# A change to a kernel

A Trainium2 kernel in raw Bass. Each change is traced through the code before it is run; then its result is given, and at the end why.

## The inputs

From the reference program:

~~~python
kernel_name = 'mk_gnn_preln_d1_gnn_r8_6732b0'
~~~

The reference program's inputs, by name, type and shape:

~~~text
x: float32 [12500, 256]
src: int32 [212500]
dst: int32 [212500]
edge_attr_128: float32 [212500, 128]
node_vec1: float32 [12500, 1]
node_vec1_n2: float32 [12500, 1]
L0_gnn_z_in: float32 [512, 256]
L0_gnn_z_out: float32 [512, 256]
L0_gnn_W_cent: float32 [1, 256]
L0_gnn_b_cent: float32 [256]
L0_gnn_W_vor: float32 [1, 256]
L0_gnn_b_vor: float32 [256]
L0_gnn_W_sum: float32 [128, 256]
L0_gnn_b_sum: float32 [256]
~~~

## The kernel

This version passes the check below. Parts that the changes do not touch are left out, as marked.

~~~python
from contextlib import ExitStack
import concourse.bass as bass
from concourse import mybir
ALU = mybir.AluOpType
ACT = mybir.ActivationFunctionType
F32 = mybir.dt.float32
BF16 = mybir.dt.bfloat16
F16 = mybir.dt.float16
I32 = mybir.dt.int32
P = 128
TABLES = 0
QUAD = 4
LOAD_TILES = 5
EDGE_SLOTS = 6
NODE_P = 125
# ... lines 16 to 22 left out
ROW_GROUP = 4
PAIR_ROWS = P * ROW_GROUP
PAIR_SLOTS = 4
STAGE = 2
TABLE_SLOTS = 3
LATE_SLOTS = 14
INDEX_RING = 8
HOT_RING = 3
LOAD_AHEAD = 4
# ... lines 32 to 40 stand in the diff
    E, F = edge.shape
    DEG = z_in.shape[0]
    KZ = DEG // P
    FULL = E // P
    REST = E - FULL * P
    NT = FULL + (REST > 0)
    NQ = -(-NT // QUAD)
    NW = N // NODE_P
    SW = SORT_WINDOWS
    HALVES = NW // SW
    LOC = HALVES * NODE_P
    ROW = F + 1
    NTP = NQ * QUAD
    NLOAD = FULL // LOAD_TILES
    assert N == NW * NODE_P and NODE_P <= P and NW <= P and F == P and NW == HALVES * SW and HALVES == 2 and LOC <= 256
    assert NT % QUAD == 1 and REST > 0 and FULL % LOAD_TILES == 0 and DEG % P == 0
    assert NW % X_WINDOWS == 0 and DEG <= 2048 and sum(SEGMENT_QUADS) == NQ and SW * QUAD <= 512
# ... lines 58 to 68 left out
    sums = nc.dram_tensor("sums", (P, piece0[NS], LOC), F32).ap()
    def tiles(q):
        return range(min(QUAD, NT - q * QUAD))
    def scattered(slot, n):
        return sum(1 for c in range(min(n, FULL)) if c // LOAD_TILES % EDGE_SLOTS == slot)
    key_chunks = [(0, 0, HEAD), (0, HEAD, NTP // 2), (0, NTP // 2, NT), (1, 0, NTP // 2), (1, NTP // 2, NT)]
# ... lines 75 to 94 stand in the diff
    for i in range(SRC_KEYS, KEYS):
        put(quad0[1] + i - SRC_KEYS, ("keys", i, 0))
    for s in range(1, NS):
        put(quad0[s] - 4, ("starts", s, 0))
# ... lines 99 to 104 stand in the diff
            put(q, todo["totals"].pop(0)[1])
        left = [x for x in todo["piece"] if x[0] < s]
        if q >= quad0[s] + LAG and left:
            for _ in range(min(-(-len(left) // max(1, quad0[s + 1] - 4 - q)), len(left))):
                put(q, todo["piece"].pop(0)[1])
        if q >= STATS0 and todo["stats"]:
            put(q, todo["stats"].pop(0)[1])
        while q >= KEYS1 and todo["main"]:
            kind, i = todo["main"][0][1][0], todo["main"][0][0]
            if kind == "z" and todo["stats"]:
# ... lines 115 to 121 stand in the diff
                break
    assert not todo["totals"] and not todo["stats"]
    after = [x[1] for x in todo["piece"]] + [x[1] for x in todo["main"]]
    early = [(s, w) for s in range(2) for w in range(SW)]
    late = [(s, w) for w in range(SW) for s in range(2, NS)]
    tables_in = early + late
    store_start = list(range(0, SW, STORE_WINDOWS)) + [SW]
    with ExitStack() as ctx:
        def sb(name, shape, dt=F32):
            return ctx.enter_context(nc.sbuf_tensor(name, shape, dt))
        def sem(name):
            return ctx.enter_context(nc.semaphore(name))
        base = sb("base", [P, NW, D])
        work = base[:, :, :].rearrange("p a b -> p (a b)")
        src_i = work[:, 0:NT].bitcast(I32)
        dst_i = work[:, NTP:NTP + NT].bitcast(I32)
        edge_ring = sb("edge_ring", [P, EDGE_SLOTS, LOAD_TILES, ROW])
        late_ring = edge_ring[:, :, :, :].rearrange("p a b f -> p (a b f)")[:, 0:LATE_SLOTS * LOC].rearrange(
            "p (a n) -> p a n", n=LOC)
        edge_last = sb("edge_last", [P, ROW])
        key_f = sb("key_f", [P, NTP])
# ... lines 143 to 160 stand in the diff
        ident_h = sb("ident_h", [P, P], F16)
        before_b = sb("before_b", [P, P], BF16)
        after_b = sb("after_b", [P, P], BF16)
        unmark_b = sb("unmark_b", [P, P], BF16)
        ones_b = sb("ones_b", [P, P], BF16)
        ones_f = sb("ones_f", [P, P])
        mark_col = sb("mark_col", [P, 1])
        iota_n = sb("iota_n", [P, LOC])
# ... lines 169 to 178 left out
        lists = sb("lists", [P, 5, SW])
# ... lines 180 to 187 left out
        piece_ring = sb("piece_ring", [P, PAIR_SLOTS, ROW_GROUP, ROW])
        hot_n = sb("hot_n", [P, 2, ROW_GROUP, LOC])
        carry = sb("carry", [P, 2, P])
        stage = sb("stage", [P, 2, STAGE, LOC])
        table_ring = sb("table_ring", [P, TABLE_SLOTS, LOC])
        bins = sb("bins", [P, KZ])
        vec_cols = sb("vec_cols", [P, 2, NW])
        rows_b = sb("rows_b", [P, 5, D])
        w_sb = sb("w_sb", [P, D])
        stats = sb("stats", [P, 2, 6])
# ... lines 198 to 204 stand in the diff
        bank = [ctx.enter_context(nc.psum_tensor(f"bank{i}", [P, 512], F32)) for i in range(8)]
# ... lines 206 to 213 stand in the diff
        s_dst_in = sem("s_dst_in")
        s_const_in = sem("s_const_in")
        s_z_in = sem("s_z_in")
        s_fill_out = sem("s_fill_out")
        s_edge = [sem(f"s_edge{i}") for i in range(EDGE_SLOTS)]
        s_edge_last = sem("s_edge_last")
        s_x = [sem(f"s_x{i}") for i in range(NW // X_WINDOWS)]
# ... lines 221 to 224 left out
        s_table_in = [sem(f"s_table_in{i}") for i in range(TABLE_SLOTS)]
        s_late_in = [sem(f"s_late_in{i}") for i in range(LATE_SLOTS)]
# ... lines 227 to 243 left out
        s_pos = sem("s_pos")
# ... lines 245 to 247 left out
        s_hot_n = sem("s_hot_n")
        s_piece = sem("s_piece")
        s_carry = sem("s_carry")
        s_staged = sem("s_staged")
        s_hot = sem("s_hot")
        s_count = sem("s_count")
        s_mean = sem("s_mean")
# ... lines 255 to 261 stand in the diff
        s_pre = sem("s_pre")
        s_norm = sem("s_norm")
        s_gate = sem("s_gate")
        s_node = sem("s_node")
        s_y = sem("s_y")
        s_added = sem("s_added")
        def by_partition(ap):
            return ap.rearrange("(p w) d -> p w d", w=NW)
        def wait_scattered(eng, n):
            for slot in range(EDGE_SLOTS):
                if scattered(slot, n):
                    eng.wait_ge(s_scatter[slot], 16 * scattered(slot, n))
            if n > FULL:
                eng.wait_ge(s_scatter_last, 16)
        def wait_sums(eng, n):
            stores = -(-n // STAGE)
            for b in range(2):
                if (stores + 1 - b) // 2:
                    eng.wait_ge(s_sum_out[b], 16 * ((stores + 1 - b) // 2))
        def table_at(j):
            if j < NE:
                return table_ring[:, j % TABLE_SLOTS, :], s_table_in[j % TABLE_SLOTS], 16 * (j // TABLE_SLOTS + 1)
            slot, turn = (j - NE) % LATE_SLOTS, (j - NE) // LATE_SLOTS
            return late_ring[:, slot, :], s_late_in[slot], 16 * (turn + 1)
        def load_table(eng, j):
            s, w = tables_in[j]
# ... lines 288 to 304 stand in the diff
            sp.dma_start(src_i[:, 0:FULL], src[0:FULL * P].rearrange("(p t) -> p t", p=P)).then_inc(s_src_in, 16)
            def load_edges(g):
                if g >= EDGE_SLOTS:
                    sp.wait_ge(s_scatter[g % EDGE_SLOTS], 16 * LOAD_TILES * (g // EDGE_SLOTS))
                sp.dma_start(edge_ring[:, g % EDGE_SLOTS, :, 0:F],
# ... lines 310 to 312 left out
            sp.dma_start(dst_i[:, 0:FULL], dst[0:FULL * P].rearrange("(p t) -> p t", p=P)).then_inc(s_dst_in, 16)
            for g in range(1, EDGE_SLOTS):
                load_edges(g)
            sp.wait_ge(s_cleared, 1)
            sp.dma_start(edge_last[0:REST, 0:F], edge[FULL * P:E, :]).then_inc(s_edge_last, 16)
            for s in range(NS):
                sp.dma_start(area[s][edges_in[s]:edges_in[s] + PAIR_ROWS, :].rearrange("(p k) f -> p (k f)", p=P),
                             fill).then_inc(s_fill_out, 16)
            for k, v in enumerate((cent, vor)):
                sp.dma_start(vec_cols[0:NODE_P, k, :], v.rearrange("(p w) o -> p (w o)", w=NW)).then_inc(s_const_in, 16)
            for k, v in enumerate((w_cent, w_vor, b_cent, b_vor, b_sum)):
                row = v if k < 2 else v.rearrange("(o d) -> o d", o=1)
                sp.dma_start(rows_b[:, k, :], row[0].partition_broadcast(P)).then_inc(s_const_in, 16)
            sp.dma_start(w_sb[:, :], w_sum).then_inc(s_const_in, 16)
# ... lines 327 to 333 stand in the diff
                for p0, p1 in ((0, WIDE_P), (WIDE_P, NODE_P)):
                    sp.dma_start(base[p0:p1, w0:w1, :], by_partition(x)[p0:p1, w0:w1, :]).then_inc(s_x[i], 16)
            def load_piece(s, c):
                n = piece0[s] + c
                if c == 0:
                    sp.wait_ge(s_fill_out, 16 * NS)
                    wait_scattered(sp, min(quad0[s + 1] * QUAD, NT))
                    sp.wait_ge(s_lists, s + 1)
                if n >= PAIR_SLOTS:
                    sp.wait_ge(s_piece, n - PAIR_SLOTS + 1)
                row = sp.value_load(row_i[32 * (s % 2):32 * (s % 2) + 1, c:c + 1], min_val=0, max_val=edges_in[s])
                sp.dma_start(piece_ring[:, n % PAIR_SLOTS, :, :].rearrange("p k f -> p (k f)"),
                             area[s][bass.ds(row, PAIR_ROWS), :].rearrange("(p k) f -> p (k f)", k=ROW_GROUP)
                             ).then_inc(s_piece_in[n % PAIR_SLOTS], 16)
            X0 = quad0[1] + 4
            for q in range(NQ):
# ... lines 350 to 352 left out
                if X0 <= q < X0 + 2 * len(s_x) and (q - X0) % 2 == 0:
                    if q == X0:
                        sp.wait_ge(s_keys, KEYS)
                    x_windows((q - X0) // 2)
                for what, s, i in side[q] + (after if q == NQ - 1 else []):
                    if what == "z":
# ... lines 359 to 370 stand in the diff
            sp.wait_ge(s_out, 16 * 4 * (len(store_start) - 1))
        @block.gpsimd
        def _(pool):
            g = nc.gpsimd
            g.iota(pid[:, :], pattern=[[0, 1]], base=0, channel_multiplier=1,
                   allow_small_or_imprecise_dtypes=True).then_inc(s_made, 1)
            g.iota(iota_n[:, :], pattern=[[1, LOC]], base=0, channel_multiplier=0,
                   allow_small_or_imprecise_dtypes=True).then_inc(s_made, 1)
            g.iota(iota_w[:, :, :, :], pattern=[[1, SW], [0, 2 * QUAD]], base=0, channel_multiplier=0,
                   allow_small_or_imprecise_dtypes=True).then_inc(s_made, 1)
            g.iota(iota_c[:, :], pattern=[[1, CMAX]], base=0, channel_multiplier=0,
                   allow_small_or_imprecise_dtypes=True).then_inc(s_made, 1)
            g.iota(iota_loc[:, :, :, :], pattern=[[1, LOC], [0, 2 * QUAD]], base=0, channel_multiplier=0,
                   allow_small_or_imprecise_dtypes=True).then_inc(s_made, 1)
            g.iota(bins[:, :], pattern=[[P, KZ]], base=0, channel_multiplier=1,
                   allow_small_or_imprecise_dtypes=True).then_inc(s_made, 1)
            for q in range(NQ):
                pool.wait_ge(s_index, q + 1)
                for t in tiles(q):
# ... lines 390 to 392 left out
                    if c < FULL:
                        load, slot, at = c // LOAD_TILES, c // LOAD_TILES % EDGE_SLOTS, c % LOAD_TILES
                        if at == 0:
                            pool.wait_ge(s_row_key, load + 1)
                        g.indirect_dma_start(rows, bass.IndirectOffsetOnAxis(index, 0), edge_ring[:, slot, at, :],
# ... lines 398 to 402 left out
            for j in range(NE, len(tables_in)):
                if tables_in[j][0] < NS - 1:
                    load_table(pool, j)
        @block.vector
        def _(dve):
            v = nc.vector
            chained = [0]
            def mark(ins):
                chained[0] += 1
                ins.then_inc(s_chain, 1)
                return chained[0]
            def need(count):
                dve.wait_ge(s_chain, count)
            def link(ins):
                need(mark(ins))
            link(v.memset(fill, -1.0))
            v.memset(src_i[:, FULL:NT], 0)
            v.memset(dst_i[:, FULL:NT], 0)
            v.memset(edge_last[:, :], 0.0)
            v.memset(halves[:, :, NT:NTP], -1.0)
            v.memset(src_w[:, NT:NTP], -1.0)
            v.memset(key_f[:, NT:NTP], 0.0)
            v.memset(mark_col[:, :], -MARK)
            v.memset(ones_b[:, :], 1.0).then_inc(s_cleared, 1)
            link(v.memset(ones_f[:, :], 1.0))
            dve.wait_ge(s_made, 2)
            v.tensor_scalar(ident[:, :], iota_n[:, 0:P], pid[:, :], None, ALU.is_equal)
            v.tensor_scalar(ident_h[:, :], iota_n[:, 0:P], pid[:, :], None, ALU.is_equal)
            v.tensor_scalar(unmark_b[:, :], iota_n[:, 0:P], pid[:, :], -MARK, ALU.is_equal, ALU.mult)
            v.tensor_scalar(after_b[:, :], iota_n[:, 0:P], pid[:, :], None, ALU.is_le)
            link(v.tensor_scalar(junk[:, :, :].rearrange("p t n -> p (t n)")[:, 0:P], iota_n[:, 0:P], pid[:, :], MARK,
                                 ALU.is_equal, ALU.mult))
# ... lines 435 to 440 stand in the diff
                k, c0, c1 = key_chunks[i]
                whole = (src_i, dst_i)[k][:, c0:c1]
                quot, rest, over = (work[:, (2 + j) * NTP + c0:(2 + j) * NTP + c1] for j in range(3))
                work_i = work[:, 5 * NTP + c0:5 * NTP + c1].bitcast(I32)
                dve.wait_ge((s_src_in, s_dst_in)[k], 32)
                link(v.tensor_scalar(rest, whole, -(NW - 1) / 2, 1.0 / NW, ALU.add, ALU.mult))
                link(v.tensor_copy(work_i, rest))
                link(v.tensor_copy(quot, work_i))
                link(v.scalar_tensor_tensor(out=rest, in0=quot, scalar=-float(NW), in1=whole, op0=ALU.mult, op1=ALU.add))
                link(v.tensor_scalar(over, rest, float(NW), None, ALU.is_ge))
                link(v.tensor_tensor(quot, quot, over, ALU.add))
                link(v.scalar_tensor_tensor(out=rest, in0=over, scalar=-float(NW), in1=rest, op0=ALU.mult, op1=ALU.add))
                link(v.tensor_scalar(over, rest, float(SW), None, ALU.is_ge))
                link(v.scalar_tensor_tensor(out=rest, in0=over, scalar=-float(SW), in1=rest, op0=ALU.mult, op1=ALU.add))
                link(v.scalar_tensor_tensor(out=quot, in0=over, scalar=float(NODE_P), in1=quot, op0=ALU.mult, op1=ALU.add))
                if k == 0:
                    v.scalar_tensor_tensor(out=key_f[:, c0:c1], in0=rest, scalar=256.0, in1=quot,
                                           op0=ALU.mult, op1=ALU.add)
                full = min(c1, FULL) - c0
                for to in (halves[:, 2 + k, :], src_w[:, :])[0:2 - k]:
                    v.tensor_copy(to[:, c0:c0 + full], rest[:, 0:full])
                    if c1 > FULL:
                        v.tensor_scalar(to[:, FULL:NT], rest[:, full:full + 1], valid[:, 0:1], valid[:, 1:2],
                                        ALU.mult, ALU.add)
                v.tensor_copy(halves[:, k, c0:c1], quot).then_inc(s_keys, 1)
                dve.wait_ge(s_keys, i + 1)
            def hot_tiles(to, h):
                return v.tensor_tensor(to, src_w[:, h * QUAD:(h + 1) * QUAD].unsqueeze(1).to_broadcast([P, SW, QUAD]),
                                       iota_w[:, :, 0, :], ALU.is_equal)
            def totals(h):
# ... lines 471 to 473 left out
            def starts(s):
# ... lines 475 to 480 left out
                v.tensor_tensor(start_of[:, s % 2, :], upto[:, 0:SW * QUAD], counts[:, 0:SW * QUAD], ALU.subtract).then_inc(s_starts, 1)
                dve.wait_ge(s_starts, s + 1)
            def make_lists(s):
# ... lines 484 to 487 left out
                many, ends, begins, origin, change = (lists[:, i, :] for i in range(5))
                link(v.scalar_tensor_tensor(out=n_int[:, 0, :], in0=end, scalar=PAIR_ROWS - 1.0, in1=first,
                                            op0=ALU.add, op1=ALU.subtract))
                link(v.tensor_scalar(n_int[:, 1, :], n_int[:, 0, :], -PAIR_ROWS, None, ALU.bitwise_and))
                link(v.tensor_scalar(many, n_int[:, 1, :], 1.0 / PAIR_ROWS, 1.0, ALU.mult, ALU.max))
                link(v.tensor_tensor_scan(ends, ones_f[:, 0:1].to_broadcast([P, SW]), many, 0.0, ALU.mult, ALU.add))
                link(v.tensor_tensor(begins, ends, many, ALU.subtract))
                link(v.scalar_tensor_tensor(out=origin, in0=begins, scalar=-float(PAIR_ROWS), in1=first,
                                            op0=ALU.mult, op1=ALU.add))
                v.tensor_copy(change[:, 0:1], origin[:, 0:1])
                v.tensor_scalar(last_i[:, s, 0:SW - 1], ends[:, 0:SW - 1], piece0[s] - 1.0, None, ALU.add)
                v.memset(last_i[:, s, SW - 1:SW], piece0[s] + C - 1)
                v.tensor_tensor(change[:, 1:SW], origin[:, 1:SW], origin[:, 0:SW - 1], ALU.subtract).then_inc(s_list_row, 1)
                dve.wait_ge(s_list_col, s + 1)
                link(v.tensor_copy(cols[0:SW, :], ps_total[0:SW, 0:2]))
                v.tensor_scalar(step[0:SW, 0:C], iota_c[0:SW, 0:C], cols[0:SW, 0:1], None, ALU.is_ge).then_inc(s_step, 1)
                dve.wait_ge(s_first_row, s + 1)
                link(v.scalar_tensor_tensor(out=row_f[:, 0:C], in0=iota_c[:, 0:C], scalar=float(PAIR_ROWS),
                                            in1=ps_total[:, 0:C], op0=ALU.mult, op1=ALU.add))
                if s >= 2:
                    dve.wait_ge(s_staged, piece0[s - 1])
                at = slice(32 * b, 32 * b + 1)
                v.tensor_scalar(row_i[at, 0:C], row_f[at, 0:C], float(edges_in[s]), None, ALU.min).then_inc(s_first_taken, 1)
                dve.wait_ge(s_window_of, s + 1)
                v.memset(same[:, b, 0:1], 0.0)
                link(v.tensor_scalar(wkey[:, b, 0:C], ps_total[:, 0:C], -1.0, 256.0, ALU.add, ALU.mult))
                v.tensor_tensor(same[:, b, 1:C], wkey[:, b, 1:C], wkey[:, b, 0:C - 1], ALU.is_equal).then_inc(s_lists, 1)
                dve.wait_ge(s_lists, s + 1)
            def piece(s, c):
                n = piece0[s] + c
                if c == 0:
                    dve.wait_ge(s_lists, s + 1)
                dve.wait_ge(s_piece_in[n % PAIR_SLOTS], 16 * (n // PAIR_SLOTS + 1))
# ... lines 521 to 527 stand in the diff
            def hist(h):
                if h >= 2:
                    dve.wait_ge(s_count, h - 1)
                n, c = len(tiles(h)), h * QUAD
                for hot, iota, k, bins_ in ((hot_loc, iota_loc, 0, LOC), (hot_win, iota_w, 2, SW)):
                    last = v.tensor_tensor(hot[:, h % 2, :, :, 0:n],
                                           halves[:, k:k + 2, c:c + n].unsqueeze(1).to_broadcast([P, bins_, 2, n]),
                                           iota[:, :, :, 0:n], ALU.is_equal)
                last.then_inc(s_hot, 1)
            def stat(w):
# ... lines 538 to 540 left out
                    dve.wait_ge(s_mean, w - 1)
                link(v.bn_stats(stats[0:NODE_P, w % 2, :], base[0:NODE_P, w, :]))
                v.bn_aggr(meanvar[0:NODE_P, w, :], stats[0:NODE_P, w % 2, :]).then_inc(s_mean, 1)
                if w == NW - 1:
                    dve.wait_ge(s_mean, NW)
# ... lines 546 to 557 stand in the diff
                dve.wait_ge(s_root, 1)
# ... lines 559 to 567 stand in the diff
                if w >= 2:
# ... lines 569 to 591 stand in the diff
                for part in (gate[0:NODE_P, b, 0:D], gate[0:NODE_P, b, D:2 * D]):
# ... lines 593 to 602 stand in the diff
                v.tensor_tensor(acc, ps_z[b][0:NODE_P, 0:D], acc, ALU.add).then_inc(s_node, 1)
                yield
            def node(w):
                works = ([node_args(w)] if w < NW else []) + ([node_sum(w - 1)] if w > 0 else [])
# ... lines 607 to 613 stand in the diff
                v.tensor_tensor(base[0:NODE_P, w, :], ps_y[n % 2][0:NODE_P, 0:D], base[0:NODE_P, w, :],
                                ALU.add).then_inc(s_added, 1)
            def hot_rows(q):
                if q >= HOT_RING:
                    dve.wait_ge(s_based, q - HOT_RING + 1)
# ... lines 619 to 626 left out
            keys(0)
            dve.wait_ge(s_made, 3)
            for h in range(quad0[1]):
                totals(h)
# ... lines 631 to 633 left out
            for q in range(NQ):
                if q + 1 < NQ:
                    hot_rows(q + 1)
                for what, s, i in side[q] + (after if q == NQ - 1 else []):
                    if what == "keys":
                        keys(s)
                    elif what == "totals":
                        totals(s)
                    elif what == "starts":
                        starts(s)
                    elif what == "lists":
                        make_lists(s)
                    elif what == "hist":
                        hist(s)
                    elif what == "stats":
                        stat(s)
                    elif what == "degrees":
                        degrees()
                    elif what == "node":
                        node(s)
# ... lines 654 to 662 stand in the diff
                if c < pieces[NS - 1]:
                    piece(NS - 1, c)
# ... lines 665 to 671 stand in the diff
            act.wait_ge(s_cleared, 1)
            act.dma_start(src_i[0:REST, FULL:NT], src[FULL * P:E].rearrange("(p t) -> p t", t=1)).then_inc(s_src_in, 16)
            act.dma_start(dst_i[0:REST, FULL:NT], dst[FULL * P:E].rearrange("(p t) -> p t", t=1)).then_inc(s_dst_in, 16)
            def positions(q):
                act.wait_ge(s_rank, q + 1)
# ... lines 677 to 679 left out
                part = ps_rank.rearrange("p (w t) -> p w t", t=QUAD)
                for t in range(QUAD):
                    last = a.activation(junk[:, t, :], part[:, :, t], ACT.Relu, bias=mark_col[:, :],
                                        accum_out=pos_f[:, q % 4, t:t + 1])
                last.then_inc(s_pos, 1)
            def row_keys(g):
                act.wait_ge(s_keys, 1 if (g + 1) * LOAD_TILES <= HEAD else SRC_KEYS)
                act.wait_ge(s_edge[g % EDGE_SLOTS], 16 * (g // EDGE_SLOTS + 1))
                a.activation(edge_ring[:, g % EDGE_SLOTS, :, F], key_f[:, g * LOAD_TILES:(g + 1) * LOAD_TILES],
                             ACT.Copy).then_inc(s_row_key, 1)
            def piece(s, c):
# ... lines 691 to 695 left out
                a.activation(carry[:, n % 2, :], ident[:, :], ACT.Copy,
                             scale=same[:, s % 2, c:c + 1]).then_inc(s_carry, 1)
# ... lines 698 to 701 left out
                a.activation(stage[:, b, n % STAGE, :], ps_piece[n % 2][:, 0:LOC], ACT.Copy).then_inc(s_staged, 1)
# ... lines 703 to 708 left out
            for q in range(NQ):
# ... lines 710 to 713 left out
                if q == NQ - 2:
                    act.wait_ge(s_edge_last, 16)
                    a.activation(edge_last[:, F:ROW], key_f[:, FULL:NT], ACT.Copy).then_inc(s_row_key, 1)
                for what, s, i in side[q] + (after if q == NQ - 1 else []):
                    if what == "degrees":
                        act.wait_ge(s_var, 1)
                        a.activation(rstd[0:NODE_P, 1, :], rstd[0:NODE_P, 0, :], ACT.Sqrt).then_inc(s_root, 1)
# ... lines 721 to 731 stand in the diff
                        piece(s, i)
            ahead = pieces[NS - 1] - SW
            lag = LOAD_LAG
            for c in range(pieces[NS - 1] + lag):
                if c < pieces[NS - 1]:
                    piece(NS - 1, c)
                if c >= ahead + lag:
                    load_table(act, NE + (c - ahead - lag) * LATE + LATE - 1)
        @block.tensor
        def _(pe):
            t_ = nc.tensor
            def totals(h):
# ... lines 744 to 747 left out
                t_.matmul(ps_total[:, 0:SW * QUAD], ones_b[:, :], hot_t[:, h % 2, :, :].rearrange("p w t -> p (w t)"),
                          start=(h == quad0[s]), stop=(h == quad0[s + 1] - 1)).then_inc(s_total, 1)
            def make_lists(s):
                C = pieces[s]
                pe.wait_ge(s_list_row, s + 1)
                t_.matmul(ps_total[0:SW, 0:1], lists[0:1, 2, :], ones_f[0:1, 0:1], start=True, stop=True)
                t_.matmul(ps_total[0:SW, 1:2], lists[0:1, 4, :], ones_f[0:1, 0:1], start=True,
                          stop=True).then_inc(s_list_col, 1)
                pe.wait_ge(s_step, s + 1)
                t_.matmul(ps_total[:, 0:C], cols[0:SW, 1:2].to_broadcast([SW, P]), step[0:SW, 0:C], start=True,
                          stop=True).then_inc(s_first_row, 1)
                pe.wait_ge(s_first_taken, s + 1)
                t_.matmul(ps_total[:, 0:C], ones_f[0:SW, :], step[0:SW, 0:C], start=True,
                          stop=True).then_inc(s_window_of, 1)
            def rank(q):
                s = segment_of(q)
                if q == quad0[s]:
                    pe.wait_ge(s_starts, s + 1)
                    t_.matmul(ps_rank, ident[:, :], start_of[:, s % 2, :], start=True, stop=True)
                pe.wait_ge(s_hot_w, q + 1)
                hot = hot_w[:, q % HOT_RING, :, :].rearrange("p w t -> p (w t)")
                t_.matmul(ps_rank, before_b[:, :], hot, start=False, stop=True,
                          skip_group_check=True).then_inc(s_rank, 1)
            def rebase(q):
                pe.wait_ge(s_pos, q + 1)
                hot = hot_w[:, q % HOT_RING, :, :].rearrange("p w t -> p (w t)")
                t_.matmul(ps_rank, after_b[:, :], hot, start=False, stop=False, skip_group_check=True)
                t_.matmul(ps_rank, unmark_b[:, :], hot, start=False, stop=True, skip_group_check=True).then_inc(s_based, 1)
            def piece(s, c):
# ... lines 777 to 780 left out
                to = ps_piece[n % 2][:, 0:LOC]
                for k in range(ROW_GROUP):
                    last = t_.matmul(to, piece_ring[:, n % PAIR_SLOTS, k, 0:F], hot_n[:, n % 2, k, :], start=(k == 0),
                                     stop=(c == 0 and k == ROW_GROUP - 1))
                if c > 0:
                    pe.wait_ge(s_carry, n + 1)
                    pe.wait_ge(s_staged, n)
                    last = t_.matmul(to, carry[:, n % 2, :], stage[:, (n - 1) // STAGE % 2, (n - 1) % STAGE, :],
                                     start=False, stop=True)
                last.then_inc(s_piece, 1)
            def product(n, i, slots):
                half = i % 2 * NODE_P
                if n >= 2:
                    pe.wait_ge(s_added, n - 1)
                for k, j in enumerate(slots):
                    table, landed, count = table_at(j)
                    pe.wait_ge(landed, count)
                    last = t_.matmul(ps_y[n % 2][0:NODE_P, 0:D], table[:, half:half + NODE_P], w_sb[:, :],
                                     start=(k == 0), stop=(k == len(slots) - 1))
                last.then_inc(s_y, 1)
            def count(h):
                pe.wait_ge(s_hot, h + 1)
                for t in tiles(h):
# ... lines 804 to 829 stand in the diff
            for q in range(NQ):
                rank(q)
                for what, s, i in side[q] + (after if q == NQ - 1 else []):
                    if what == "totals":
                        totals(s)
                    elif what == "lists":
                        make_lists(s)
                    elif what == "hist":
# ... lines 838 to 849 stand in the diff
                            spread_degrees(s + 1)
                        pick_z(s)
# ... lines 852 to 860 stand in the diff
                if c < pieces[NS - 1]:
                    piece(NS - 1, c)
# ... lines 863 to 869 stand in the diff
    import numpy as _np
    import concourse.bacc as _bacc
    from concourse import mybir as _mybir
    from concourse.bass_utils import run_bass_kernel_spmd as _run
    nc = _bacc.Bacc("TRN2", target_bir_lowering=False, num_devices=1)
    arrays, aps = {}, {}
    for name in _INS:
        a = _np.ascontiguousarray(inputs[name])
        arrays[f"in_{name}_dram"] = a
        aps[name] = nc.dram_tensor(f"in_{name}_dram", a.shape, _mybir.dt.from_np(a.dtype), kind="ExternalInput").ap()
    n, d = inputs['x'].shape
    f = inputs['edge_attr_128'].shape[1]
    out = nc.dram_tensor("out_0_dram", (n, d), _mybir.dt.float32, kind="ExternalOutput").ap()
    tables = [nc.dram_tensor(f"table{t}", (n // NODE_P * P, f), _mybir.dt.float32).ap() for t in range(TABLES)]
# ... lines 884 to 888 left out
~~~

## The check

Each version is built for the chip and then run in the instruction-level simulator with its race detector on. The run must end, and the outputs must be finite and agree with the reference within bounds. A version can fail by a data race, a semaphore race, a deadlock, NaN or inf, wrong values, a read of memory that it has not written, or a refusal by the build. The simulator fills memory that was never written with NaN and refuses most reads of bytes that still belong to an earlier tile.

## Change 1, to the kernel above

~~~diff
--- before.py
+++ after.py
@@ -32,9 +32,12 @@
 MARK = 2.0 ** 18
 LOAD_LAG = STAGE + 4
 PRODUCT_LAG = LOAD_LAG + 4
-BUDGET = 4.3
-COST = {"keys": 8.0, "totals": 0.22, "starts": 2.0, "lists": 8.0, "hist": 1.5, "stats": 0.65, "z": 0.0, "degrees": 12.0,
-        "node": 4.6, "piece": 1.5, "table": 0.7}
+BUDGET = 4.9
+BACKLOG = 2.0
+BASE = (0.35, 0.75)
+COST = {"keys": (8.0, 0.0), "totals": (0.2, 0.2), "starts": (2.0, 0.0), "lists": (8.0, 2.0), "hist": (1.35, 1.1),
+        "stats": (0.62, 0.0), "z": (0.0, 0.0), "degrees": (2.0, 1.0), "node": (3.8, 2.9), "piece": (1.15, 1.45),
+        "table": (0.45, 0.55)}
 def gnn_kernel(nc, x, src, dst, edge, cent, vor, z_in, z_out, w_cent, b_cent, w_vor, b_vor, w_sum, b_sum,
                tables, out):
     N, D = x.shape
@@ -75,20 +78,23 @@
     KEYS = len(key_chunks)
     SRC_KEYS = 3
     assert HEAD >= SEGMENT_QUADS[0] * QUAD
+    def window(v):
+        return v // HALVES + v % HALVES * SW
     side = [[] for _ in range(NQ)]
     LAG = INDEX_RING + 2
     todo = {"totals": [(s, ("totals", h, 0)) for s in range(1, NS) for h in range(quad0[s], quad0[s + 1])],
             "piece": [(s, ("piece", s, c)) for s in range(NS - 1) for c in range(pieces[s])],
             "main": ([(0, ("hist", h, 0)) for h in range(NQ)] + [(0, ("z", 0, 0)), (0, ("degrees", 0, 0))]
                      + [(0, ("node", w, 0)) for w in range(NW + 1)]
-                     + [(s, ("table", s, i)) for s in range(2) for i in range(NW)]),
+                     + [(1, ("table", 1, i)) for i in range(NW)]),
             "stats": [(0, ("stats", w, 0)) for w in range(NW)]}
     KEYS1 = quad0[1] + KEYS - SRC_KEYS
     STATS0 = quad0[1] + 50
-    spent = [0.0] * NQ
+    backlog = [0.0, 0.0]
     def put(q, item):
         side[q].append(item)
-        spent[q] += COST[item[0]]
+        for e in range(2):
+            backlog[e] += COST[item[0]][e]
     put(0, ("lists", 0, 0))
     for i in range(1, SRC_KEYS):
         put(i - 1, ("keys", i, 0))
@@ -99,6 +105,8 @@
         put(quad0[s] - 3, ("lists", s, 0))
     for q in range(2, NQ):
         s = segment_of(q)
+        for e in range(2):
+            backlog[e] = max(0.0, backlog[e] + BASE[e] - BUDGET)
         left = [x for x in todo["totals"] if x[0] == s + 1]
         n = -(-len(left) // max(1, quad0[s + 1] - 5 - q)) if s + 1 < NS and q < quad0[s + 1] - 4 else 0
         for _ in range(min(n, len(left))):
@@ -115,7 +123,7 @@
                 break
             if kind == "table" and (any(x[0] <= i for x in todo["piece"]) or q < quad0[i + 1] + LAG):
                 break
-            if spent[q] and spent[q] + COST[kind] > BUDGET:
+            if max(backlog[e] + min(COST[kind][e], BUDGET) for e in range(2)) > BUDGET + BACKLOG:
                 break
             put(q, todo["main"].pop(0)[1])
             if kind in ("z", "degrees"):
@@ -143,18 +151,19 @@
         src_w = sb("src_w", [P, NTP], BF16)
         ZW, NH = 2 * KZ * D, 2 * KZ * NODE_P
         HL, HW = 2 * QUAD * LOC, 2 * QUAD * SW
-        shared = sb("shared", [P, max(NH + 3 * ZW // 2 + ZW, HL + HW + HL // 2 + 2 * NTP)])
+        shared = sb("shared", [P, max(2 * NH + ZW + 6 * D + 2 * NODE_P, HL + HW + HL // 2 + 2 * NTP)])
         def counting(at, n):
             return shared[:, at:at + n].bitcast(BF16)
         hot_loc = counting(0, HL).rearrange("p (b h k t) -> p b h k t", b=2, k=2, t=QUAD)
         hot_win = counting(HL, HW).rearrange("p (b h k t) -> p b h k t", b=2, k=2, t=QUAD)
         iota_loc = counting(HL + HW, HL // 2).rearrange("p (h k t) -> p h k t", k=2, t=QUAD)
         halves = counting(HL + HW + HL // 2, 2 * NTP).rearrange("p (k t) -> p k t", k=4)
-        z_hot = shared[:, 0:NH].bitcast(BF16).rearrange("p (b k i n) -> p b k i n", b=2, i=2, k=KZ)
-        z_parts = shared[:, NH:NH + 3 * ZW // 2].bitcast(BF16).rearrange("p (i n) -> p i n", i=3)
-        z_f = shared[:, NH + 3 * ZW // 2:NH + 3 * ZW // 2 + ZW]
-        gate = z_f[:, 0:4 * D].rearrange("p (b n) -> p b n", b=2)
-        normed = z_f[:, 4 * D:6 * D].rearrange("p (b n) -> p b n", b=2)
+        z_hot = shared[:, 0:2 * NH].rearrange("p (b k n) -> p b k n", b=2, k=KZ)
+        z_sb = shared[:, 2 * NH:2 * NH + ZW]
+        gate = shared[:, 2 * NH + ZW:2 * NH + ZW + 4 * D].rearrange("p (b n) -> p b n", b=2)
+        normed = shared[:, 2 * NH + ZW + 4 * D:2 * NH + ZW + 6 * D].rearrange("p (b n) -> p b n", b=2)
+        deg_all = shared[:, 2 * NH + ZW + 6 * D:2 * NH + ZW + 6 * D + 2 * NODE_P].bitcast(F16).rearrange(
+            "p (b n) -> p b n", b=2)
         hot_w = sb("hot_w", [P, HOT_RING, SW, QUAD], BF16)
         hot_t = sb("hot_t", [P, 2, SW, QUAD], BF16)
         ident = sb("ident", [P, P])
@@ -198,7 +207,7 @@
         meanvar = sb("meanvar", [P, NW, 2])
         rstd = sb("rstd", [P, 3, NW])
         shift = sb("shift", [P, NW])
-        outdeg = sb("outdeg", [P, NW])
+        b_of = sb("b_of", [P, 2, D])
         degc = sb("degc", [P, 2, LOC], F16)
         out_count = sb("out_count", [P, LOC])
         fill = piece_ring[:, 0, :, :].rearrange("p k f -> p (k f)")
@@ -206,8 +215,9 @@
         ps_rank = bank[0][:, 0:SW * QUAD]
         ps_total = bank[1]
         ps_piece = bank[2:4]
-        ps_out_count, ps_in_count = bank[4][0:SW, 0:LOC], bank[5][0:SW, 0:LOC]
-        ps_deg = [bank[6], bank[4]]
+        ps_out_count, ps_in_count = bank[5][0:SW, 0:LOC], bank[5][0:SW, 256:256 + LOC]
+        iota_ps = bank[4][:, 0:LOC]
+        ps_deg = bank[6]
         ps_z = [bank[7], bank[5]]
         ps_y = bank[6:8]
         s_src_in = sem("s_src_in")
@@ -255,7 +265,8 @@
         s_var = sem("s_var")
         s_root = sem("s_root")
         s_deg = sem("s_deg")
-        s_turned = sem("s_turned")
+        s_deg_all = sem("s_deg_all")
+        s_b_of = sem("s_b_of")
         s_degrow = sem("s_degrow")
         s_zhot = sem("s_zhot")
         s_z = sem("s_z")
@@ -288,17 +299,18 @@
             to, landed, _ = table_at(j)
             if j < NE:
                 if j >= TABLE_SLOTS:
-                    eng.wait_ge(s_y, y_of[j - TABLE_SLOTS])
+                    eng.wait_ge(*used[j - TABLE_SLOTS])
             elif j < NE + LATE_SLOTS:
                 wait_scattered(eng, NT)
             else:
-                eng.wait_ge(s_y, y_of[j - LATE_SLOTS])
+                eng.wait_ge(*used[j - LATE_SLOTS])
             wait_sums(eng, piece0[s] + edges_in[s] // PAIR_ROWS + w + 1)
             at = eng.value_load(last_i[0:1, s, w:w + 1], min_val=0, max_val=piece0[NS] - 1)
             eng.dma_start(to, sums[:, bass.ds(at, 1), :].rearrange("p o f -> p (o f)")).then_inc(landed, 16)
         NE = len(early)
         LATE = NS - 2
-        y_of = [2 * j + 2 for j in range(NE)] + [2 * NE + 2 * ((j - NE) // LATE) + 2 for j in range(NE, len(tables_in))]
+        used = ([(s_z, 2 * w + 2) for w in range(SW)] + [(s_y, 2 * w + 2) for w in range(SW)]
+                + [(s_y, NW + 2 * w + 2) for w in range(SW) for _ in range(LATE)])
         block = ctx.enter_context(nc.Block())
         @block.sync
         def _(sp):
@@ -327,7 +339,7 @@
             def z_tables():
                 sp.wait_ge(s_count, NQ)
                 for k, z in enumerate((z_in, z_out)):
-                    sp.dma_start(z_f[:, k * KZ * D:(k + 1) * KZ * D].rearrange("p (c d) -> p c d", c=KZ),
+                    sp.dma_start(z_sb[:, k * KZ * D:(k + 1) * KZ * D].rearrange("p (c d) -> p c d", c=KZ),
                                  z.rearrange("(c p) d -> p c d", p=P)).then_inc(s_z_in, 16)
             def x_windows(i):
                 w0, w1 = i * X_WINDOWS, (i + 1) * X_WINDOWS
@@ -359,12 +371,14 @@
                         z_tables()
                     elif what == "piece":
                         load_piece(s, i)
+                    elif what == "node" and s < NW and s % 2 == 0:
+                        load_table(sp, s // 2)
                     elif what == "table" and i % 2 == 0:
                         load_table(sp, s * SW + i // 2)
             for c in range(pieces[NS - 1]):
                 load_piece(NS - 1, c)
             for w0, w1 in zip(store_start, store_start[1:]):
-                sp.wait_ge(s_added, 2 * NE + 2 * w1)
+                sp.wait_ge(s_added, NW + 2 * w1)
                 for a, b in ((w0, w1), (SW + w0, SW + w1)):
                     for p0, p1 in ((0, WIDE_P), (WIDE_P, NODE_P)):
                         sp.dma_start(by_partition(out)[p0:p1, a:b, :], base[p0:p1, a:b, :]).then_inc(s_out, 16)
@@ -435,6 +449,7 @@
             v.scalar_tensor_tensor(out=before_b[:, :], in0=iota_n[:, 0:P], scalar=pid[:, :],
                                    in1=junk[:, :, :].rearrange("p t n -> p (t n)")[:, 0:P],
                                    op0=ALU.is_gt, op1=ALU.add)
+            v.tensor_copy(iota_ps, iota_n[:, :])
             link(v.tensor_scalar(valid[:, 0:1], pid[:, :], float(REST), None, ALU.is_lt))
             link(v.tensor_scalar(valid[:, 1:2], valid[:, 0:1], -1.0, None, ALU.add))
             def keys(i):
@@ -521,7 +536,7 @@
                 if n >= 2:
                     dve.wait_ge(s_piece, n - 1)
                 v.scalar_tensor_tensor(out=hot_n[:, n % 2, :, :],
-                                       in0=iota_n[:, :].unsqueeze(1).to_broadcast([P, ROW_GROUP, LOC]),
+                                       in0=iota_ps.unsqueeze(1).to_broadcast([P, ROW_GROUP, LOC]),
                                        scalar=wkey[:, s % 2, c:c + 1],
                                        in1=piece_ring[:, n % PAIR_SLOTS, :, F:ROW].to_broadcast([P, ROW_GROUP, LOC]),
                                        op0=ALU.add, op1=ALU.is_equal).then_inc(s_hot_n, 1)
@@ -546,12 +561,6 @@
                     v.tensor_scalar(rstd[0:NODE_P, 0, :], meanvar[0:NODE_P, :, 1], EPS, None, ALU.add).then_inc(s_var, 1)
             def degrees():
                 dve.wait_ge(s_count, NQ)
-                dve.wait_ge(s_z_in, 32)
-                link(v.tensor_copy(z_parts[:, 0, :], z_f))
-                link(v.tensor_tensor(z_f, z_f, z_parts[:, 0, :], ALU.subtract))
-                link(v.tensor_copy(z_parts[:, 1, :], z_f))
-                link(v.tensor_tensor(z_f, z_f, z_parts[:, 1, :], ALU.subtract))
-                link(v.tensor_copy(z_parts[:, 2, :], z_f))
                 v.tensor_copy(out_count[0:SW, :], ps_out_count)
                 v.tensor_scalar(degc[0:SW, 0, :], ps_in_count, DEG - 1.0, None, ALU.min)
                 v.tensor_scalar(degc[0:SW, 1, :], ps_out_count, DEG - 1.0, None, ALU.min).then_inc(s_deg, 1)
@@ -559,9 +568,7 @@
                 link(v.reciprocal(rstd[0:NODE_P, 2, :], rstd[0:NODE_P, 1, :]))
                 v.scalar_tensor_tensor(out=shift[0:NODE_P, :], in0=meanvar[0:NODE_P, :, 0], scalar=-1.0,
                                        in1=rstd[0:NODE_P, 2, :], op0=ALU.mult, op1=ALU.mult).then_inc(s_deg, 1)
-                dve.wait_ge(s_turned, 1)
-                v.tensor_copy(outdeg[0:NODE_P, :], bank[7][0:NODE_P, 0:NW]).then_inc(s_deg, 1)
-                dve.wait_ge(s_deg, 3)
+                dve.wait_ge(s_deg, 2)
                 dve.wait_ge(s_const_in, 16 * 8)
             def node_args(w):
                 b = w % 2
@@ -569,23 +576,24 @@
                     dve.wait_ge(s_node, w - 1)
                 for k in range(2):
                     last = v.scalar_tensor_tensor(out=gate[0:NODE_P, b, k * D:(k + 1) * D], in0=rows_b[0:NODE_P, k, :],
-                                                  scalar=vec_cols[0:NODE_P, k, w:w + 1], in1=rows_b[0:NODE_P, 2 + k, :],
+                                                  scalar=vec_cols[0:NODE_P, k, window(w):window(w) + 1], in1=rows_b[0:NODE_P, 2 + k, :],
                                                   op0=ALU.mult, op1=ALU.add)
                     if k == 0:
                         yield
                 last.then_inc(s_pre, 1)
                 yield
-                dve.wait_ge(s_degrow, w + 1)
+                dve.wait_ge(s_deg_all, w + 1)
                 if w >= 2:
                     dve.wait_ge(s_z, w - 1)
-                deg = ps_deg[b][:, 0:2 * NODE_P].unsqueeze(1)
-                v.tensor_tensor(z_hot[:, b, :, :, :].rearrange("p k i n -> p k (i n)"),
-                                deg.to_broadcast([P, KZ, 2 * NODE_P]),
-                                bins[:, :].unsqueeze(2).to_broadcast([P, KZ, 2 * NODE_P]), ALU.is_equal).then_inc(s_zhot, 1)
+                for i in range(KZ):
+                    last = v.tensor_scalar(z_hot[:, b, i, :], deg_all[:, b, :], bins[:, i:i + 1], None, ALU.is_equal)
+                    if i % 2 == 1 and i + 1 < KZ:
+                        yield
+                last.then_inc(s_zhot, 1)
                 yield
             def node_sum(w):
                 b = w % 2
-                acc = base[0:NODE_P, w, :]
+                acc = base[0:NODE_P, window(w), :]
                 dve.wait_ge(s_norm, w + 1)
                 m = mark(v.tensor_tensor(acc, acc, normed[0:NODE_P, b, :], ALU.add))
                 dve.wait_ge(s_gate, w + 1)
@@ -593,10 +601,6 @@
                     yield
                     need(m)
                     m = mark(v.tensor_tensor(acc, acc, part, ALU.add))
-                yield
-                need(m)
-                m = mark(v.scalar_tensor_tensor(out=acc, in0=rows_b[0:NODE_P, 4, :], scalar=outdeg[0:NODE_P, w:w + 1],
-                                                in1=acc, op0=ALU.mult, op1=ALU.add))
                 yield
                 need(m)
                 dve.wait_ge(s_z, w + 1)
@@ -607,7 +611,7 @@
                 while works:
                     works = [x for x in works if next(x, "done") != "done"]
             def add_product(n, i, before):
-                w = i // 2 + i % 2 * SW
+                w = window(i)
                 dve.wait_ge(s_y, n + 1)
                 if before:
                     dve.wait_ge(s_added, before)
@@ -654,9 +658,9 @@
                     elif what == "piece":
                         piece(s, i)
                     elif what == "table":
-                        if s == 0 and i == 0:
+                        if i == 0:
                             dve.wait_ge(s_node, NW)
-                        add_product(s * NW + i, i, i + 1 if s else 0)
+                        add_product(i, i, 0)
                 index(q)
             ahead = pieces[NS - 1] - SW
             for c in range(pieces[NS - 1] + PRODUCT_LAG):
@@ -665,7 +669,7 @@
                 if c >= ahead + PRODUCT_LAG:
                     w = c - ahead - PRODUCT_LAG
                     for i in (2 * w, 2 * w + 1):
-                        add_product(2 * NE + i, i, NW + i + 1)
+                        add_product(NW + i, i, i + 1)
         @block.scalar
         def _(act):
             a = nc.scalar
@@ -721,11 +725,19 @@
                     elif what == "node" and s < NW:
                         b = s % 2
                         if s == 0:
-                            act.wait_ge(s_deg, 3)
+                            act.wait_ge(s_deg, 2)
                         if s >= 2:
                             act.wait_ge(s_node, s - 1)
-                        a.activation(normed[0:NODE_P, b, :], base[0:NODE_P, s, :], ACT.Relu, bias=shift[0:NODE_P, s:s + 1],
-                                     scale=rstd[0:NODE_P, 2, s:s + 1]).then_inc(s_norm, 1)
+                        w = window(s)
+                        act.wait_ge(s_degrow, s + 1)
+                        a.activation(deg_all[:, b, :], ps_deg[:, 0:2 * NODE_P], ACT.Copy).then_inc(s_deg_all, 1)
+                        if s % 2 == 0:
+                            if s >= 4:
+                                act.wait_ge(s_z, s - 2)
+                            a.activation(b_of[0:SW, s // 2 % 2, :], rows_b[0:SW, 4, :], ACT.Copy,
+                                         scale=ident[0:SW, s // 2:s // 2 + 1]).then_inc(s_b_of, 1)
+                        a.activation(normed[0:NODE_P, b, :], base[0:NODE_P, w, :], ACT.Relu, bias=shift[0:NODE_P, w:w + 1],
+                                     scale=rstd[0:NODE_P, 2, w:w + 1]).then_inc(s_norm, 1)
                         act.wait_ge(s_pre, s + 1)
                         a.activation(gate[0:NODE_P, b, :], gate[0:NODE_P, b, :], ACT.Sigmoid).then_inc(s_gate, 1)
                     elif what == "piece":
@@ -804,26 +816,33 @@
                     for k, acc in enumerate((ps_out_count, ps_in_count)):
                         c = h * QUAD + t
                         last = t_.matmul(acc, hot_win[:, h % 2, :, k, t], hot_loc[:, h % 2, :, k, t],
-                                         start=(c == 0), stop=(c == NT - 1))
+                                         start=(c == 0 and k == 0), stop=(c == NT - 1), skip_group_check=True)
                 last.then_inc(s_count, 1)
-            def spread_degrees(w):
-                if w >= 2:
-                    pe.wait_ge(s_zhot, w - 1)
-                half = w // SW * NODE_P
-                t_.matmul(ps_deg[w % 2][:, 0:2 * NODE_P], ident_h[0:SW, w % SW:w % SW + 1].to_broadcast([SW, P]),
+            def spread_degrees(v):
+                w, half = v // 2, v % 2 * NODE_P
+                if v >= 1:
+                    pe.wait_ge(s_deg_all, v)
+                t_.matmul(ps_deg[:, 0:2 * NODE_P], ident_h[0:SW, w:w + 1].to_broadcast([SW, P]),
                           degc[0:SW, :, half:half + NODE_P], start=True, stop=True).then_inc(s_degrow, 1)
-            def pick_z(w):
-                pe.wait_ge(s_zhot, w + 1)
-                if w >= 2:
-                    pe.wait_ge(s_node, w - 1)
-                b, n = w % 2, 0
+            def pick_z(v):
+                w, half = v // 2, v % 2 * NODE_P
+                to = ps_z[v % 2][0:NODE_P, 0:D]
+                if v == 0:
+                    pe.wait_ge(s_z_in, 32)
+                    pe.wait_ge(s_const_in, 16 * 8)
+                if v >= 2:
+                    pe.wait_ge(s_node, v - 1)
+                table, landed, count = table_at(w)
+                pe.wait_ge(landed, count)
+                t_.matmul(to, table[:, half:half + NODE_P], w_sb[:, :], start=True, stop=False)
+                pe.wait_ge(s_b_of, w + 1)
+                t_.matmul(to, out_count[0:SW, half:half + NODE_P], b_of[0:SW, w % 2, :], start=False, stop=False)
+                pe.wait_ge(s_zhot, v + 1)
                 for k in range(2):
                     for c in range(KZ):
-                        for part in range(3):
-                            at = (k * KZ + c) * D
-                            last = t_.matmul(ps_z[b][0:NODE_P, 0:D], z_hot[:, b, c, k, :], z_parts[:, part, at:at + D],
-                                             start=(n == 0), stop=(n == 6 * KZ - 1))
-                            n += 1
+                        at = (k * KZ + c) * D
+                        last = t_.matmul(to, z_hot[:, v % 2, c, k * NODE_P:(k + 1) * NODE_P], z_sb[:, at:at + D],
+                                         start=False, stop=(k == 1 and c == KZ - 1))
                 last.then_inc(s_z, 1)
             for h in range(quad0[1]):
                 totals(h)
@@ -838,12 +857,6 @@
                         count(s)
                     elif what == "degrees":
                         pe.wait_ge(s_deg, 1)
-                        for half in range(HALVES):
-                            last = t_.matmul(bank[7][0:NODE_P, half * SW:(half + 1) * SW],
-                                             out_count[0:SW, half * NODE_P:(half + 1) * NODE_P], ident[0:SW, 0:SW],
-                                             start=True, stop=True)
-                        last.then_inc(s_turned, 1)
-                        pe.wait_ge(s_deg, 3)
                         spread_degrees(0)
                     elif what == "node" and s < NW:
                         if s + 1 < NW:
@@ -852,9 +865,9 @@
                     elif what == "piece":
                         piece(s, i)
                     elif what == "table":
-                        if s == 0 and i == 0:
+                        if i == 0:
                             pe.wait_ge(s_node, NW)
-                        product(s * NW + i, i, [s * SW + i // 2])
+                        product(i, i, [s * SW + i // 2])
                 rebase(q)
             ahead = pieces[NS - 1] - SW
             for c in range(pieces[NS - 1] + PRODUCT_LAG):
@@ -863,7 +876,7 @@
                 if c >= ahead + PRODUCT_LAG:
                     w = c - ahead - PRODUCT_LAG
                     for i in (2 * w, 2 * w + 1):
-                        product(2 * NE + i, i, range(NE + w * LATE, NE + (w + 1) * LATE))
+                        product(NW + i, i, range(NE + w * LATE, NE + (w + 1) * LATE))
 _INS = ['x', 'src', 'dst', 'edge_attr_128', 'node_vec1', 'node_vec1_n2', 'L0_gnn_z_in', 'L0_gnn_z_out',
         'L0_gnn_W_cent', 'L0_gnn_b_cent', 'L0_gnn_W_vor', 'L0_gnn_b_vor', 'L0_gnn_W_sum', 'L0_gnn_b_sum']
 def kernel(**inputs):
~~~

### Trace

1. Hunks in the diff's order.
- Budget and cost table: scheduling only. `COST` becomes a pair per item.
- `window(v)` is added. The segment 0 `table` items are removed, and `backlog` replaces `spent`.
- `shared` is re-laid: `z_hot` fp32, `z_sb`, `gate`, `normed`, new `deg_all` (F16).
- `outdeg` goes and `b_of` arrives.
- Both counts move to bank 5, `iota_ps` takes bank 4, and `ps_deg` becomes bank 6 alone.
- Semaphores: `s_turned` goes; `s_deg_all` and `s_b_of` come.
- Table reuse: `used` replaces `y_of`, and segment 0 tables are consumed by `pick_z`.
- SP: `z_sb` load, table load on even nodes, output waits.
- DVE: `iota_ps` copy, `degrees` cut down, `node_args`, `node_sum`, products renumbered.
- ACT: `deg_all` and `b_of` activations in `node`.
- PE: `count` start flags, `spread_degrees`, `pick_z`, product numbers.

2. Can two counts share bank 5? `start=(c == 0 and k == 0)` clears the bits of the bank in the quadrants written. The k=1 group uses columns 256 to 505 on the same SW partitions, finds its bits clear and overwrites. For c>0 both accumulate. The Trainium skill's PSUM page names this idiom: the first-matmul flag once, then disjoint columns. LOC is 250, and 256+250=506 is at most 512. Closed.

3. Bank 5 again: `ps_z[1]`. `pick_z(1)` writes it after DVE has read the counts. The last of the three reads increments `s_deg`, and PE does `pe.wait_ge(s_deg, 1)` in `degrees`. Closed by that line.

4. Bank 4: is `iota_ps` overwritten? The old users were `ps_out_count` and `ps_deg[1]`; both names moved away. It is written by `v.tensor_copy(iota_ps, iota_n[:, :])` after `dve.wait_ge(s_made, 2)`, and the next `link` follows it on DVE. In `piece` it is the only PSUM tensor input; `piece_ring` is in SBUF. Legal.

5. Bank 6: `spread_degrees(v)` waits `s_deg_all >= v`, so ACT has copied v-1. `ps_y[0]` takes the bank only after `pe.wait_ge(s_node, NW)`. Every node's sum needs its `z_hot`, hence its `deg_all`, so the reads are over.

6. Views of `shared`. `z_hot` is 2·NH = 4·KZ·125 words, which gives n=250 for b=2, k=KZ. `deg_all` is 250 words, or 500 halves, as 2×250. DEG ≤ 2048, so values up to 2047 are exact in F16. The `z_sb` DMA comes after `sp.wait_ge(s_count, NQ)`, which follows the last `hist` reads. `gate` and `normed` no longer overlie z data. PE waits `s_z_in >= 32` at v=0. Values hold.

7. Slot reuse. `deg_all[b]`: ACT waits `s_node >= s-1`, so node s-2 is finished. `z_hot[b]`: DVE waits `s_z >= w-1`. `b_of` slot `s//2%2`: at s=4 the wait is `s_z >= 2`, so nodes 0 and 1 are done. `ps_z`: `s_node >= v-1`. Table slot at j=3: `used[0]` is `(s_z, 2)`; at j=SW+3, `(s_y, 2)`; late ones `(s_y, NW+2w+2)`. The counts match two products per table.

8. Can the node loop lock up? At s=0 PE has run `spread_degrees(0)`; ACT copies it, then PE `spread_degrees(1)` sees `s_deg_all` 1. DVE node s needs ACT node s, which needs `s_node >= s-1`, set in DVE node s-1. The chain goes forward. At the last node, s=NW-1, no further spread is issued and DVE runs `node_sum(NW-1)` at item NW.

9. Can a node be scheduled before segment 0's pieces? `if kind == "table"` guards only tables, while `pick_z` now waits for a segment 0 table. The `z` item waits for all stats, which start at quad0[1]+50 and go one per quad, so nodes begin after about quad0[1]+50+NW. The segment 0 pieces are spread to end by quad0[2]-4. `SEGMENT_QUADS` is left out, so whether the second falls before the first cannot be settled here. This is a possible deadlock, not shown.

10. Products: first pass `add_product(i, i, 0)` after `s_node >= NW`; second `add_product(NW + i, i, i + 1)`. The output wait `NW + 2 * w1` matches windows i=2w, 2w+1, that is w and SW+w. Correct.

11. Arithmetic of the bias: `out_count[0:SW, half]` as stationary operand times `b_of`, whose row w alone is `b_sum`, gives outdegree times `b_sum`. This replaces the removed `outdeg` add. Correct value.

12. New read: ACT reads `rows_b[0:SW, 4, :]` for `b_of`. The writer is SP's `sp.dma_start(rows_b[:, k, :], ...).then_inc(s_const_in, 16)`; eight such DMAs make 128. What orders ACT's first read, at s=0, after it? ACT's waits there are `s_deg >= 2` and `s_degrow >= 1`.
- `s_deg` reaches 2 on the `shift` instruction; DVE's `dve.wait_ge(s_const_in, 16 * 8)` stands after that increment, so it proves nothing about it.
- `s_degrow` 1 comes from `spread_degrees(0)`, after `s_deg >= 1` only. PE's own wait on `s_const_in` is in `pick_z(0)`, after `spread_degrees(1)`, which itself waits for ACT's node 0.
- `act.wait_ge(s_pre, s + 1)`, which does lie behind DVE's constant wait, comes after the `b_of` activation.

So no printed wait orders the DMA into `rows_b` with this read. Formerly ACT touched constants only through `gate`, after `s_pre`.

13. Could later SP DMAs that ACT or DVE waited for, such as `s_x`, supply the order? They are issued after the constants on the same queue, but the Trainium skill's DMA page states that completion is not FIFO per issuing engine and that only the full count means landed. That may not close it. At s=2 the read is ordered through `s_node >= 1`, so only the first is exposed. Some ACT lines are left out; the printed ones show no wait on `s_const_in`.

14. Weighing: the unordered read of `rows_b` by ACT at node 0 is present on every schedule. In time the data will have landed long before, so values would be right, yet a race detector would see two accesses that nothing orders. The schedule question of step 9 is only possible. The forecast is a data race, with doubt from the unseen ACT lines and from how the detector treats one queue's DMAs.

Verdict before the run: it fails with a data race (chance of passing: 33 in 100).

### Result

The version passed the check. It also gave the right result on a Trainium2 chip.

## Why change 1 passed

A near version failed with a data race:

~~~text
PsumBankConflict: PSUM bank conflict (core 0): PE WRITE(bank0) and the earlier DVE READ(bank0) both use PSUM bank 0, partitions 0-31, and nothing orders them: the earlier instruction is DVE instruction #466 and engine PE is only synchronized with DVE instructions through #462.
[cut]
~~~

From that version to this one:

~~~diff
--- before.py
+++ after.py
@@ -216,7 +216,7 @@
         ps_total = bank[1]
         ps_piece = bank[2:4]
-        ps_out_count, ps_in_count = bank[4][0:SW, 0:LOC], bank[5][0:SW, 0:LOC]
-        iota_ps = bank[0][:, 256:256 + LOC]
-        ps_deg = [bank[6], bank[4]]
+        ps_out_count, ps_in_count = bank[5][0:SW, 0:LOC], bank[5][0:SW, 256:256 + LOC]
+        iota_ps = bank[4][:, 0:LOC]
+        ps_deg = bank[6]
         ps_z = [bank[7], bank[5]]
         ps_y = bank[6:8]
@@ -731,5 +731,5 @@
                         w = window(s)
                         act.wait_ge(s_degrow, s + 1)
-                        a.activation(deg_all[:, b, :], ps_deg[b][:, 0:2 * NODE_P], ACT.Copy).then_inc(s_deg_all, 1)
+                        a.activation(deg_all[:, b, :], ps_deg[:, 0:2 * NODE_P], ACT.Copy).then_inc(s_deg_all, 1)
                         if s % 2 == 0:
                             if s >= 4:
@@ -817,11 +817,11 @@
                         c = h * QUAD + t
                         last = t_.matmul(acc, hot_win[:, h % 2, :, k, t], hot_loc[:, h % 2, :, k, t],
-                                         start=(c == 0), stop=(c == NT - 1))
+                                         start=(c == 0 and k == 0), stop=(c == NT - 1), skip_group_check=True)
                 last.then_inc(s_count, 1)
             def spread_degrees(v):
                 w, half = v // 2, v % 2 * NODE_P
-                if v >= 2:
-                    pe.wait_ge(s_deg_all, v - 1)
-                t_.matmul(ps_deg[v % 2][:, 0:2 * NODE_P], ident_h[0:SW, w:w + 1].to_broadcast([SW, P]),
+                if v >= 1:
+                    pe.wait_ge(s_deg_all, v)
+                t_.matmul(ps_deg[:, 0:2 * NODE_P], ident_h[0:SW, w:w + 1].to_broadcast([SW, P]),
                           degc[0:SW, :, half:half + NODE_P], start=True, stop=True).then_inc(s_degrow, 1)
             def pick_z(v):
~~~

The easiest place to break is the PSUM home of the iota copy. DVE reads `iota_ps` in every `piece`, and the waits printed in `rank` do not hold a quad's rank matmuls until that quad's `piece` reads are done. The near version had `iota_ps = bank[0][:, 256:256 + LOC]`, in the bank of `ps_rank`, which `rank` and `rebase` keep writing. The message reports a PE write and an earlier unordered DVE read in bank 0, partitions 0-31. The pair is likely one of those matmuls and the `scalar_tensor_tensor` of `piece`. Disjoint columns do not help: the Trainium skill's PSUM page makes the hazard bank × quadrant, and the message applies that rule.

This version has `iota_ps = bank[4][:, 0:LOC]`, and no printed PE instruction writes bank 4 any more. Emptying it took two moves. Both counts share bank 5, with `start=(c == 0 and k == 0)` so that the second count's first matmul does not clear the first's bits. `ps_deg` is bank 6 alone, and `if v >= 1:` / `pe.wait_ge(s_deg_all, v)` holds each write until ACT has copied the previous one out. `ps_z[1]` takes bank 5 only behind `pe.wait_ge(s_deg, 1)`.

Before the change `piece` read `iota_n` in SBUF, so no bank was involved.

The trace in hindsight. Step 12 went wrong. It saw that `dve.wait_ge(s_const_in, 16 * 8)` follows the second `s_deg` increment, which is correct, and then took ACT's node 0 to have only its own waits. It did not follow the quad loop. The `break` under `if kind in ("z", "degrees"):` puts node 0 at least one quad after `degrees`, and ACT's `positions(q)` has `act.wait_ge(s_rank, q + 1)`. Its call and the increment of `s_hot_w` are among the lines left out; if the call stands before the quad's items and `hot_rows` makes the increment, that chain goes back through `s_hot_w` to DVE's `hot_rows`. With node 0 two or more quads after `degrees`, that `hot_rows` stands behind the constant wait, so the `rows_b` read is ordered. For a gap of one quad this chain does not reach, and the printed lines do not fix the gap, so what exactly ordered the read stays unsettled. Step 14's claim that the unordered read is present on every schedule, and its forecast of a data race, rested on step 12 and were wrong too.

Step 13 was right that completion is not FIFO per issuing engine. The deadlock left open in step 9 did not occur in the passing version. Steps 2 to 5 closed the bank moves correctly, though without noting that sharing bank 0 was the hazard avoided.

To carry over. When a constant read by DVE moves into PSUM, list every other engine that still reads or writes its bank, whatever the columns, and check what orders each. Before calling a missing wait a race, follow the waits of earlier items in the same engine's loop too.
